# Fast edge path: one transposed load of the edge state, old state turned back on the tensor engine into PSUM, and the output bias preloaded by the scalar engine

A Trainium2 kernel in raw Bass, reviewed for correctness before it was run.

## The reference

~~~python
import numpy as np
import jax
import jax.numpy as jnp
def _softmax(x, axis=-1):
    return jax.nn.softmax(x, axis=axis)
def _gelu(x):
    return jax.nn.gelu(x, approximate=True)
def _silu(x):
    return jax.nn.silu(x)
def _sigmoid(x):
    return jax.nn.sigmoid(x)
def _layernorm(x, axis=-1, eps=1e-05):
    m = jnp.mean(x, axis=axis, keepdims=True)
    v = jnp.var(x, axis=axis, keepdims=True)
    return (x - m) / jnp.sqrt(v + eps)
def _scatter_add(tgt, idx, src, axis=0):
    return tgt.at[idx].add(src)
def _segment_sum(src, seg, n):
    return jax.ops.segment_sum(src, seg, n)
kernel_name = 'mk_gnn_resnorm_d1_gnn_r32_07449a'
def setup_inputs(seed: int=0):
    np.random.seed(seed)
    _w = jnp.asarray
    def _rec_inputs():
        import jax
        import jax.numpy as jnp
        _gk = jax.random.key(seed)
        x = -0.0003713 + 1 * jax.random.normal(jax.random.fold_in(_gk, 1), (3125, 128), jnp.float32)
        src = jax.random.randint(jax.random.fold_in(_gk, 2), (50000,), 0, 3125, jnp.int32)
        dst = jnp.minimum((3125 * jax.random.uniform(jax.random.fold_in(_gk, 3), (50000,)) ** 2.0).astype(jnp.int32), 99999)
        _o = jnp.argsort(dst, stable=True)
        src = src[_o]
        dst = dst[_o]
        edge_attr_4 = 0.000669165 + 0.999965 * jax.random.normal(jax.random.fold_in(_gk, 11), (50000, 4), jnp.float32)
        return (x, src, dst, edge_attr_4)
    x, src, dst, edge_attr_4 = _rec_inputs()
    def _L0_gnn_setup():
        import jax, jax.numpy as jnp
        import numpy as np
        N_NODES = 3125
        N_EDGES = 18750
        D = 128
        H = 256
        RAW = 4
        STEPS = 4
        EPS = 1e-05
        def _swish(v):
            return v * jax.nn.sigmoid(v)
        def _layernorm(v, g, b):
            m = jnp.mean(v, axis=-1, keepdims=True)
            var = jnp.var(v, axis=-1, keepdims=True)
            return (v - m) * jax.lax.rsqrt(var + EPS) * g + b
        key = jax.random.key(seed)
        ks = jax.random.split(key, 16)
        def w(k, shape, fan_in):
            return jax.random.normal(k, shape, dtype=jnp.float32) / np.sqrt(fan_in)
        x = jax.random.normal(ks[0], (N_NODES, D), dtype=jnp.float32)
        edge_index = jax.random.randint(ks[1], (2, N_EDGES), 0, N_NODES, dtype=jnp.int32)
        edge_attr_raw = jax.random.normal(ks[2], (N_EDGES, RAW), dtype=jnp.float32)
        return {'x': x, 'edge_index': edge_index, 'edge_attr_raw': edge_attr_raw, 'enc_W': w(ks[3], (RAW, D), RAW), 'enc_b': jnp.zeros((D,), jnp.float32), 'eW1': w(ks[4], (3 * D, H), 3 * D), 'eb1': jnp.zeros((H,), jnp.float32), 'eW2': w(ks[5], (H, D), H), 'eb2': jnp.zeros((D,), jnp.float32), 'eg': jnp.ones((D,), jnp.float32), 'ebeta': jnp.zeros((D,), jnp.float32), 'nW1': w(ks[6], (2 * D, H), 2 * D), 'nb1': jnp.zeros((H,), jnp.float32), 'nW2': w(ks[7], (H, D), H), 'nb2': jnp.zeros((D,), jnp.float32), 'ng': jnp.ones((D,), jnp.float32), 'nbeta': jnp.zeros((D,), jnp.float32)}
    _L0_gnn_all = _L0_gnn_setup()
    _L0_gnn_in = {k: v for k, v in _L0_gnn_all.items() if k in ('enc_W', 'enc_b', 'eW1', 'eb1', 'eW2', 'eb2', 'eg', 'ebeta', 'nW1', 'nb1', 'nW2', 'nb2', 'ng', 'nbeta')}
    del _L0_gnn_all
    return {'x': x, 'src': src, 'dst': dst, 'edge_attr_4': edge_attr_4, 'L0_gnn_enc_W': _L0_gnn_in['enc_W'], 'L0_gnn_enc_b': _L0_gnn_in['enc_b'], 'L0_gnn_eW1': _L0_gnn_in['eW1'], 'L0_gnn_eb1': _L0_gnn_in['eb1'], 'L0_gnn_eW2': _L0_gnn_in['eW2'], 'L0_gnn_eb2': _L0_gnn_in['eb2'], 'L0_gnn_eg': _L0_gnn_in['eg'], 'L0_gnn_ebeta': _L0_gnn_in['ebeta'], 'L0_gnn_nW1': _L0_gnn_in['nW1'], 'L0_gnn_nb1': _L0_gnn_in['nb1'], 'L0_gnn_nW2': _L0_gnn_in['nW2'], 'L0_gnn_nb2': _L0_gnn_in['nb2'], 'L0_gnn_ng': _L0_gnn_in['ng'], 'L0_gnn_nbeta': _L0_gnn_in['nbeta']}
def reference(x, src, dst, edge_attr_4, L0_gnn_enc_W, L0_gnn_enc_b, L0_gnn_eW1, L0_gnn_eb1, L0_gnn_eW2, L0_gnn_eb2, L0_gnn_eg, L0_gnn_ebeta, L0_gnn_nW1, L0_gnn_nb1, L0_gnn_nW2, L0_gnn_nb2, L0_gnn_ng, L0_gnn_nbeta):
    import jax
    import jax.numpy as jnp
    def _L0_gnn_ref(x, edge_index, edge_attr_raw, enc_W, enc_b, eW1, eb1, eW2, eb2, eg, ebeta, nW1, nb1, nW2, nb2, ng, nbeta):
        import jax, jax.numpy as jnp
        import numpy as np
        N_NODES = 3125
        N_EDGES = 18750
        D = 128
        H = 256
        RAW = 4
        STEPS = 4
        EPS = 1e-05
        def _swish(v):
            return v * jax.nn.sigmoid(v)
        def _layernorm(v, g, b):
            m = jnp.mean(v, axis=-1, keepdims=True)
            var = jnp.var(v, axis=-1, keepdims=True)
            return (v - m) * jax.lax.rsqrt(var + EPS) * g + b
        src = edge_index[0]
        dst = edge_index[1]
        edge_attr = _swish(edge_attr_raw @ enc_W + enc_b)
        for _ in range(STEPS):
            e_in = jnp.concatenate([edge_attr, x[src], x[dst]], axis=-1)
            e_upd = _layernorm(_swish(e_in @ eW1 + eb1) @ eW2 + eb2, eg, ebeta)
            edge_attr = edge_attr + e_upd
            agg = jax.ops.segment_sum(edge_attr, dst, num_segments=N_NODES)
            n_in = jnp.concatenate([x, agg], axis=-1)
            x = x + _layernorm(_swish(n_in @ nW1 + nb1) @ nW2 + nb2, ng, nbeta)
        return x
    edge_index = jnp.stack([src, dst])
    x = _layernorm(x + _L0_gnn_ref(x, edge_index, edge_attr_4, L0_gnn_enc_W, L0_gnn_enc_b, L0_gnn_eW1, L0_gnn_eb1, L0_gnn_eW2, L0_gnn_eb2, L0_gnn_eg, L0_gnn_ebeta, L0_gnn_nW1, L0_gnn_nb1, L0_gnn_nW2, L0_gnn_nb2, L0_gnn_ng, L0_gnn_nbeta), axis=-1)
    return x
_drawn_inputs = setup_inputs
def setup_inputs(seed=0):
    import zlib
    import numpy as np
    out = dict(_drawn_inputs(seed))
    spreads = {'L0_gnn_enc_b': (0.0, 0.1),
     'L0_gnn_eb1': (0.0, 0.1),
     'L0_gnn_eb2': (0.0, 0.1),
     'L0_gnn_eg': (1.0, 0.2),
     'L0_gnn_ebeta': (0.0, 0.1),
     'L0_gnn_nb1': (0.0, 0.738),
     'L0_gnn_nb2': (0.0, 0.487),
     'L0_gnn_ng': (1.0, 0.2),
     'L0_gnn_nbeta': (0.0, 0.1)}
    factors = {}
    for name, (base, spread) in spreads.items():
        noise = np.random.default_rng([zlib.crc32(name.encode()), seed]).standard_normal(out[name].shape)
        drawn = base * np.exp(spread * noise) if base else spread * noise
        out[name] = jnp.asarray(drawn.astype(out[name].dtype))
    for name, factor in factors.items():
        out[name] = (out[name] * factor).astype(out[name].dtype)
    return out
~~~

## The kernel before

This version passed the check below.

Parts that the change does not touch are left out, as marked.

~~~python
from contextlib import ExitStack
import concourse.bass as bass
from concourse import mybir
F32, F16, F8, I32 = mybir.dt.float32, mybir.dt.float16, mybir.dt.float8e4, mybir.dt.int32
ALU = mybir.AluOpType
ACT = mybir.ActivationFunctionType
AX = mybir.AxisListType
ds = bass.ds
P = 128
N, E = 3125, 50000
D, H, RAW, STEPS, EPS = 128, 256, 4, 4, 1e-5
TPG = 4
GE = TPG * P
G1 = -(-E // GE)
NT = -(-N // P)
NPAD = NT * P
G2 = (E + NT * (GE - 1)) // GE
G2 += G2 % 2
LAST = E - (G1 - 1) * GE
CH = 5
NCH = NT // CH
CW = CH * P
EP, EC = 125, 400
R = 4
R8 = 8
R12 = 12
LAG = 4
EARLY = 4
SHIFTS = (16, 24, 32, 40, 48)
HALF_N = P // 2
HALF_E = GE // 2
SORT = 15616
SCRATCH = SORT + GE * 12
ARENA = SCRATCH + 4400
RSQRT_SEED = float(0x5F3759DF)
NEWTON = 3
NEWTON_OPS = 2 + 3 * NEWTON
def build_program(nc, x_in, src_in, dst_in, attr_in, enc_W, enc_b, eW1, eb1, eW2, eb2, eg, ebeta,
                  nW1, nb1, nW2, nb2, ng, nbeta, out):
    ctx = ExitStack()
    with ctx:
        def sb(name, shape, dt):
            return ctx.enter_context(nc.sbuf_tensor(name, shape, dt))
        def sem(name):
            return ctx.enter_context(nc.semaphore(name))
        def dram(name, shape, dt):
            return nc.dram_tensor(name, shape, dt, kind="Internal").ap()
# ... lines 48 to 101 left out
            return v if dt == F32 else v.bitcast(dt)
        hh = [take(GE, F16).rearrange("p (k e) -> p k e", k=2) for _ in range(2)]
        hl = [take(GE, F16).rearrange("p (k e) -> p k e", k=2) for _ in range(2)]
        sq = [take(GE) for _ in range(2)]
        st_in = [take(GE, F16).rearrange("p (t c) -> p t c", t=TPG) for _ in range(R8)]
        st_out = [take(GE, F16).rearrange("p (t c) -> p t c", t=TPG) for _ in range(R)]
        gu = [take(GE) for _ in range(R)]
        e_new = [take(GE) for _ in range(R)]
        rows_at = cut[0]
        rows = [take(TPG * H, F16).rearrange("p (t c) -> p t c", t=TPG) for _ in range(R)]
        q_at = cut[0]
        q_win = [take(H, F16) for _ in range(R)]
        eT = [take(GE, F16).rearrange("p (k e) -> p k e", k=2) for _ in range(R)]
        both = [take(GE // 2) for _ in range(R12)]
        oh = [x[:, 0:GE // 4].bitcast(F8) for x in both]
        oht = [x[:, GE // 4:GE // 2].bitcast(F8) for x in both]
        nv = [take(2 * TPG) for _ in range(2)]
        rs = [take(2 * TPG) for _ in range(2)]
        nt = [take(2 * TPG) for _ in range(2)]
        xf = [take(CW).rearrange("p (t f) -> p t f", t=CH) for _ in range(2)]
        stn = [take(8) for _ in range(2)]
        nvn = take(8)
        ntn = take(8)
        bst = take(CH * 6).rearrange("p (t s) -> p t s", t=CH)
        bag = take(CH * 2).rearrange("p (t s) -> p t s", t=CH)
        vf = take(CH)
        nvf = [take(CH) for _ in range(2)]
        nmf = [take(CH) for _ in range(2)]
        ntf = take(CH)
# ... lines 131 to 183 left out
        g_fill = gtake(8 * 8, I32)
        g_stage = [gtake(8, I32) for _ in range(2)]
        g_spos = [gtake(2, I32)[:, 0:1] for _ in range(2)]
        g2 = arena[:, SORT:SCRATCH].bitcast(I32)
        g_all = g2[0:G2, 0:GE * 8].rearrange("p (e w) -> p e w", w=8)
        g_attr2 = g2[0:G2, GE * 8:GE * 12].rearrange("p (e w) -> p e w", w=RAW)
        psum = ctx.enter_context(nc.psum_tensor("psum", [P, 8, 512], F32))
        def ps_h(k):
            return psum[:, 2 * k:2 * k + 2, :]
        def ps_v(k):
            return psum[:, 4 + k, :]
        ps_t = psum[:, 6, :].bitcast(F16)
        ps_a = psum[:, 7, :]
        def nothing(*unused):
            pass
        class Sems:
            def __init__(self, prefix):
                self.prefix, self.made = prefix, {}
            def __call__(self, name):
                if name not in self.made:
                    self.made[name] = sem(f"{self.prefix}_{name}")
                return self.made[name]
        SU = Sems("setup")
        GS = Sems("general")
        Z = Sems("init")
        ES = Sems("edge")
        ND = Sems("node")
# ... lines 211 to 232 left out
        def setup_sp(sp):
# ... lines 234 to 275 left out
            sp.wait_ge(SU("relrow"), 16)
            sp.wait_ge(SU("cols"), 4)
            sp.wait_ge(SU("weights"), 1)
            sp.wait_ge(SU("xcopy"), 1)
            sp.sem_inc(phase, 1)
        NW = 16 * (15 + 2 * TPG)
# ... lines 282 to 297 left out
        def setup_pool(pool):
            pool.memset(d_int[:, :], 1 << 20).then_inc(SU("pads"), 1)
            pool.memset(s_int[:, :], 0).then_inc(SU("pads"), 1)
            pool.memset(enc_bd[:, :, :], 0.0).then_inc(SU("zeroed"), 1)
            pool.memset(ones16[:, :], 1.0).then_inc(SU("const"), 1)
            pool.memset(ident32[:, :], 0.0).then_inc(SU("ident"), 1)
            pool.iota(part_iota[:, :], pattern=[[0, 1]], base=0, channel_multiplier=1,
                      allow_small_or_imprecise_dtypes=True).then_inc(SU("const"), 1)
            pool.iota(part_int[:, :], pattern=[[0, 1]], base=0, channel_multiplier=1).then_inc(SU("const"), 1)
            pool.iota(node_iota[:, :], pattern=[[1, P]], base=0, channel_multiplier=0,
                      allow_small_or_imprecise_dtypes=True).then_inc(SU("const"), 1)
            pool.wait_ge(SU("ident"), 1)
            pool.affine_select(out=ident32[:, :], in_=ident32[:, :], compare_op=ALU.not_equal, fill=1.0,
# ... lines 311 to 339 left out
        def setup_dve(dve):
# ... lines 341 to 414 left out
            dve.wait_ge(SU("relT"), 1)
            dve.tensor_copy(rel_all[:, :, 0:G2], psum[:, 2, :].rearrange("p (t g) -> p t g", t=TPG)[:, :, 0:G2]).then_inc(SU("cols"), 1)
            dve.wait_ge(SU("srcT"), 1)
            dve.tensor_copy(idx_all[:, :, :].rearrange("p g t -> p t g"),
                            psum[:, 3, :].rearrange("p (t g) -> p t g", t=TPG)[:, :, 0:G2]).then_inc(SU("cols"), 1)
            dve.wait_ge(SU("winT"), 1)
            dve.tensor_copy(win[0:1, 0:G2], psum[0:1, 0, 128:128 + G2]).then_inc(SU("cols"), 1)
            dve.tensor_scalar(half_win[0:1, :, 0:G2], psum[0:1, 0, 2 * P:4 * P].rearrange("a (h g) -> a h g", h=2)[:, :, 0:G2], 2.0, None, ALU.mult).then_inc(SU("cols"), 1)
            dve.wait_ge(SU("w"), NW)
            done(dve.tensor_copy(w1_hi[:, :], tmpw[:, 0:H]))
            done(dve.tensor_tensor(w1_lo[:, :], tmpw[:, 0:H], w1_hi[:, :], ALU.subtract))
            w2 = tmpv[:, 0:2 * D].rearrange("p (k f) -> p k f", k=2)
            def centre(w, cols):
                done(dve.tensor_reduce(cols, w, AX.X, ALU.add))
                done(dve.tensor_scalar(cols, cols, -1.0 / D, None, ALU.mult))
# ... lines 430 to 533 left out
        class Groups:
            U = R
            def __init__(self, S, lo, hi):
                self.S, self.lo, self.hi = S, lo, hi
            def loop(self, eng, body, back, ahead):
                U = self.U
# ... lines 540 to 555 left out
        class Init:
# ... lines 557 to 563 left out
            def sp(self, sp):
# ... lines 565 to 581 left out
                def store_state(g):
# ... lines 583 to 585 left out
                    sp.wait_ge(S("lo"), count(g))
                    sp.dma_start(state[g, :, :], st0[g % R].rearrange("p t c -> p (t c)")).then_inc(S(f"st{g % R}"), 16)
                def store_tables(t):
                    if t not in self.tiles:
# ... lines 590 to 599 left out
                for j in range(R):
                    g = max(x for x in here if x % R == j)
                    sp.wait_ge(S(f"st{j}"), ring(g))
                    sp.wait_ge(S(f"oh{j}"), ring(g))
                for j in range(2):
                    if self.tiles:
                        sp.wait_ge(S(f"tab{j}"), 16 * len(range(j, NT, 2)))
                sp.wait_ge(S("deg"), self.hi)
            def pe(self, pe):
                S, here, count, ring = self.S, self.here, self.count, self.ring
                def turn(g):
                    if g not in here:
                        return
                    pe.wait_ge(S(f"at{g % R}"), ring(g))
                    if g - 2 in here:
                        pe.wait_ge(S("atlo"), count(g - 2))
                    pe.transpose(psum[0:TPG * RAW + 1, g % 2, 0:P], at_in[g % R], ident32[:, :]).then_inc(S("atT"), 1)
                def encode(g):
# ... lines 618 to 622 left out
                    pe.matmul(psum[:, 2 + g % 2, :], at16[g % 2][0:96, :], enc16[:, :],
                              start=True, stop=True).then_inc(S("encm"), 1)
                def counts(g):
                    if g not in here:
# ... lines 627 to 640 left out
                def project(t):
# ... lines 642 to 648 left out
                    pe.matmul(psum[:, 7, 0:H], ones16[:, :], p_bias[:, :], start=False, stop=True,
                              skip_group_check=True).then_inc(S("tab_pq"), 1)
                pe.wait_ge(S("one"), R + 2)
                turn(self.lo)
# ... lines 653 to 660 left out
            def act(self, act):
# ... lines 662 to 678 left out
                def high(g):
# ... lines 680 to 683 left out
                    if g - R in here:
                        act.wait_ge(S(f"st{k}"), ring(g - R))
                    act.copy(st0[k][:, :, 0:D], e0[k].rearrange("p (t f) -> p t f", t=TPG)).then_inc(S("hi"), 1)
                def nodes_turned(t):
                    if t not in self.tiles:
                        return
                    act.wait_ge(S("tab_turn"), t + 1)
                    act.copy(xT_all[:, t * P:(t + 1) * P], psum[:, 6, 0:P]).then_inc(S("tab_xT"), 1)
                def tables_high(t):
                    if t not in self.tiles:
                        return
                    act.wait_ge(S("tab_pq"), t + 1)
                    if t >= 2:
                        act.wait_ge(S(f"tab{t % 2}"), 16 * (t // 2))
                    act.copy(pq0[t % 2][:, :, 0, :], psum[:, 7, :].rearrange("p (k h) -> p k h", k=2)).then_inc(S("tab_hi"), 1)
                act.wait_ge(S("one"), R + 2)
                turned(self.lo)
# ... lines 701 to 715 left out
            def dve(self, dve):
                S, here, count, ring = self.S, self.here, self.count, self.ring
                def matrices_of(g):
# ... lines 719 to 721 left out
                    if g - R in here:
                        dve.wait_ge(S(f"oh{k}"), ring(g - R))
                        dve.wait_ge(S("degm"), count(g - R))
                    dve.tensor_tensor(oh0[k].rearrange("p (t n) -> p t n", t=TPG),
                                      node_iota[:, :].unsqueeze(1).to_broadcast([P, TPG, P]),
                                      rel_all[:, :, g:g + 1].to_broadcast([P, TPG, P]), ALU.is_equal, saturate=False).then_inc(S("oh"), 1)
                    dve.wait_ge(S(f"rb{k}"), ring(g))
                    dve.tensor_scalar(oht0[k], rel_b[k], part_cmp[:, :], None, ALU.is_equal, saturate=False).then_inc(S("oht"), 1)
                def add_counts(g):
                    if g not in here:
# ... lines 732 to 735 left out
                    dve.wait_ge(S("degm"), count(g))
                    dve.tensor_tensor(degree[:, ds(w, P)], degree[:, ds(w, P)], psum[:, 4 + g % 2, 0:P], ALU.add).then_inc(S("deg"), 1)
                def low_attributes(g):
                    if g not in here:
# ... lines 740 to 765 left out
        class Edge(Groups):
            U = R8
            def __init__(self, S, lo, hi, wide, per_step):
                super().__init__(S, lo, hi)
                self.wide, self.per_step = wide, per_step
            def last_step(self, s):
                return isinstance(s, int) and s == STEPS - 1
            def ring(self, s, i, off, r=R):
                return s * len(range(off % r, self.per_step, r)) + i * (self.U // r) + off // r + 1
            def gathered(self, s, g):
# ... lines 776 to 785 left out
            def sp(self, sp, s):
                S = self.S
                c = lambda g: s * self.per_step + g + 1
                here = range(self.lo, self.hi)
                def load(g):
# ... lines 791 to 793 left out
                    if g - R8 in here:
                        sp.wait_ge(S("new"), c(g - R8))
                        sp.wait_ge(S("transposed"), c(g - R8))
                    sp.dma_start(st_in[k8].rearrange("p t c -> p (t c)"), state[g, :, :]).then_inc(S(f"st{k8}"), 16)
                    if g - R in here:
                        sp.wait_ge(S("h"), c(g - R))
# ... lines 800 to 811 left out
                def store(g):
# ... lines 813 to 815 left out
                    sp.wait_ge(S("el"), c(g))
                    sp.dma_start(state[g, :, :], st_out[k].rearrange("p t c -> p (t c)")).then_inc(S(f"out{k}"), 16)
                for g in range(self.lo - 3, self.hi + LAG + 3):
                    load(g + 3)
                    load_sum(g - LAG)
                    store(g - LAG - 3)
                if s < STEPS - 1:
                    for j in range(R):
                        g = max(x for x in here if x % R == j)
                        sp.wait_ge(S(f"out{j}"), 16 * self.ring(s, 0, g))
                sp.wait_ge(S("added"), c(self.hi - 1))
                fence(sp)
            def fast_sp(self, sp, s, tables_or_result):
                S = self.S
                c = lambda g, s=s: s * G1 + g + 1
                latest = lambda g, ring: max(x for x in range(G1) if x % ring == g % ring)
                def load_state(g, s):
                    k8 = g % R8
                    if g >= R8:
                        sp.wait_ge(S("new"), c(g - R8, s))
                    elif s:
                        sp.wait_ge(S("new"), c(latest(g, R8), s - 1))
                    if s:
                        sp.wait_ge(S(f"out{g % R}"), 16 * self.ring(s - 1, 0, g))
                    sp.dma_start(st_in[k8].rearrange("p t c -> p (t c)"), state[g, :, :]).then_inc(S(f"st{k8}"), 16)
                def load_matrices(g, s):
                    if g >= R:
                        sp.wait_ge(S("h"), c(g - R, s))
                    elif s:
                        sp.wait_ge(S("h"), c(latest(g, R), s - 1))
                    if g >= R12:
                        sp.wait_ge(S("sum"), c(g - R12, s))
                    elif s:
                        sp.wait_ge(S("sum"), c(latest(g, R12), s - 1))
                    k = g % R
                    sp.dma_start(eT[k], state[g, :, :].rearrange("p (t c) -> (p t) c", t=TPG), transpose=True).then_inc(S(f"et{k}"), 16)
                    sp.dma_start(both[g % R12], matrices[g, :, :]).then_inc(S(f"oh{g % R}"), 16)
                def load_rows(g):
                    k = g % R
                    for h in range(2):
                        w = sp.value_load(half_win[0:1, h, g:g + 1], min_val=0, max_val=2 * (N - HALF_N))
                        sp.dma_start(q_win[k][:, h * H:(h + 1) * H],
                                     q_table.rearrange("n (s e) -> (n s) e", s=2)[ds(w, P), :]).then_inc(S(f"q{k}"), 16)
                def store(g):
                    sp.wait_ge(S("el"), c(g))
                    sp.dma_start(state[g, :, :], st_out[g % R].rearrange("p t c -> p (t c)")).then_inc(S(f"out{g % R}"), 16)
                for g in range(G1 + LAG + 6):
                    if g < G1:
# ... lines 864 to 875 left out
            def pool(self, pool, s):
                S = self.S
# ... lines 878 to 891 left out
            def pe_parts(self, pe, s):
                S, U = self.S, self.U
                c = lambda i, off: s * self.per_step + U * i + off + 1
                def turn(i, off):
                    if not self.has(i, off):
                        return
                    k8 = off % R8
                    pe.wait_ge(S(f"st{k8}"), 16 * self.ring(s, i, off, R8))
                    if self.has(i, off - 1):
                        pe.wait_ge(S("eT"), c(i, off - 1))
                    for p in range(2):
                        for t in range(TPG):
# ... lines 904 to 906 left out
                def hidden(i, off):
# ... lines 908 to 911 left out
                    if self.wide:
                        pe.wait_ge(S(f"q{k}"), 48 * self.ring(s, i, off))
                    else:
                        pe.wait_ge(S(f"oh{k}"), 16 * self.ring(s, i, off))
                        pe.wait_ge(S(f"q{k}"), 32 * self.ring(s, i, off))
                    if self.has(i, off - 2):
                        pe.wait_ge(S("hl"), c(i, off - 2))
# ... lines 919 to 930 left out
                                          start=h == 0, stop=False, skip_group_check=True)
                    pe.wait_ge(*self.gathered_dyn(s, i, off))
                    for t in range(TPG):
                        for half in range(2):
                            for p in range(2):
                                x = pe.matmul(ps_h(k2)[:, half, t * P:(t + 1) * P],
                                              rows[k][:, t, p * H + half * D:p * H + half * D + D], ident16[:, :],
                                              start=False, stop=False, skip_group_check=True)
                    x.then_inc(S("src"), 1)
                    if self.wide:
                        pe.wait_ge(S("eT"), c(i, off))
                    else:
                        pe.wait_ge(S(f"et{k}"), 16 * self.ring(s, i, off))
                    for half in range(2):
                        cols = slice(half * D, (half + 1) * D)
                        for w, p in ((w1_hi, 0), (w1_hi, 1), (w1_lo, 0)):
                            x = pe.matmul(ps_h(k2)[:, half, :], w[:, cols], eT[k2 if self.wide else k][:, p, :],
                                          start=False, stop=w is w1_lo, skip_group_check=True)
                    x.then_inc(S("h"), 1)
                def output(i, off):
                    if not self.has(i, off):
                        return
                    k2 = off % 2
                    if self.has(i, off - 2):
                        pe.wait_ge(S("gu"), c(i, off - 2))
                    pe.matmul(ps_v(k2), ones16[:, :], v_bias[:, :], start=True, stop=False, skip_group_check=True)
                    pe.wait_ge(S("hl"), c(i, off))
                    for t in range(TPG):
                        for half in range(2):
                            for h, w in ((hh, w2_hi), (hh, w2_lo), (hl, w2_hi)):
                                x = pe.matmul(ps_v(k2)[:, t * P:(t + 1) * P], h[k2][:, half, :].rearrange("c (q t) -> c t q", t=TPG)[:, t, :], w[:, half, :],
                                              start=False, stop=half == 1 and h is hl, skip_group_check=True)
                    x.then_inc(S("v"), 1)
                def node_sums(i, off):
                    if not self.has(i, off):
                        return
                    k = off % R
                    pe.wait_ge(S("el"), c(i, off))
                    if self.has(i, off - 1):
                        pe.wait_ge(S("added"), c(i, off - 1))
                    m = k if self.wide else off % R12
                    if self.wide:
                        pe.wait_ge(S(f"oh{k}"), 16 * self.ring(s, i, off))
                    fence(pe)
                    for t in range(TPG):
                        for p in range(2):
                            x = pe.matmul(ps_a[:, 0:P], st_out[k][:, t, p * D:(p + 1) * D], oh[m][:, t * P:(t + 1) * P],
                                          start=t == 0 and p == 0, stop=t == TPG - 1 and p == 1, skip_group_check=True)
                    x.then_inc(S("sum"), 1)
                return turn, hidden, output, node_sums
            def pe(self, pe, s):
                turn, hidden, output, node_sums = self.pe_parts(pe, s)
                turn(0, self.lo)
                turn(0, self.lo + 1)
                def body(i):
                    for j in range(self.U):
                        hidden(i, j)
                        if self.runs(i, j):
                            turn(i, j + 2)
                        output(i, j - 1)
                        node_sums(i, j - LAG - 3)
                self.loop(pe, body, back=LAG + 3, ahead=2)
            def fast_pe(self, pe, s, node):
                turn, hidden, output, node_sums = self.pe_parts(pe, s)
                node_hidden, node_output, node_tables_of = node.pe_parts(pe, s)
                if s:
                    pe.wait_ge(ND("plo"), NT * s)
                for g in range(G1):
                    hidden(0, g)
                    output(0, g - 1)
                    node_sums(0, g - LAG - 3)
                output(0, G1 - 1)
                node_sums(0, G1 - 7)
                node_hidden(0)
                node_sums(0, G1 - 6)
                node_hidden(1)
                node_sums(0, G1 - 5)
                pe.wait_ge(self.S("gu"), s * G1 + G1)
                node_output(0, nothing)
                node_sums(0, G1 - 4)
                node_hidden(2)
                node_sums(0, G1 - 3)
                node_output(1, nothing)
                node_sums(0, G1 - 2)
                node_hidden(3)
                node_sums(0, G1 - 1)
                node_output(2, nothing)
                pe.wait_ge(self.S("added"), s * G1 + G1)
                node_tables_of(0)
                node_output(3, nothing)
                node_tables_of(1)
                node_hidden(4)
# ... lines 1023 to 1026 left out
            def act_parts(self, act, s):
                S, U = self.S, self.U
                c = lambda i, off: s * self.per_step + U * i + off + 1
                def silu(i, off):
# ... lines 1031 to 1034 left out
                    if self.has(i, off - 2):
                        act.wait_ge(S("v"), c(i, off - 2))
                    act.activation(hh[k2], ps_h(k2), ACT.Silu).then_inc(S("hh"), 1)
                    act.activation(ps_h(k2), ps_h(k2), ACT.Silu).then_inc(S("h32"), 1)
                def squares(i, off):
                    if not self.has(i, off):
# ... lines 1041 to 1052 left out
                def turned(i, off):
# ... lines 1054 to 1059 left out
                    act.copy(eT[k2].rearrange("c k (q t) -> c k t q", t=TPG),
                             ps_t[:, :].rearrange("c (k t q) -> c k t q", k=2, t=TPG)).then_inc(S("eT"), 1)
                def high(i, off):
                    if not self.has(i, off):
                        return
                    k = off % R
                    act.wait_ge(S("new"), c(i, off))
                    if self.has(i, off - R):
                        act.wait_ge(S("sum"), c(i, off - R))
                        if not self.last_step(s):
                            act.wait_ge(S(f"out{k}"), 16 * self.ring(s, i, off - R))
                    elif not self.wide and s:
                        act.wait_ge(S(f"out{k}"), 16 * self.ring(s - 1, 0, max(x for x in range(G1) if x % R == k)))
                    act.copy(st_out[k][:, :, 0:D], e_new[k].rearrange("p (t f) -> p t f", t=TPG)).then_inc(S("eh"), 1)
                return silu, turned, squares, high
            def act(self, act, s):
                silu, turned, squares, high = self.act_parts(act, s)
                turned(0, self.lo)
                turned(0, self.lo + 1)
                def body(i):
                    for j in range(self.U):
                        silu(i, j)
                        if self.runs(i, j):
                            turned(i, j + 2)
                        squares(i, j - 1)
                        high(i, j - LAG - 1)
                self.loop(act, body, back=LAG + 1, ahead=2)
            def fast_act(self, act, s, node):
                silu, turned, squares, high = self.act_parts(act, s)
                node_hidden, node_output, node_tables_of, normalise = node.act_parts(act, s)
                for g in range(G1):
                    silu(0, g)
                    squares(0, g - 1)
                    high(0, g - LAG - 1)
                squares(0, G1 - 1)
                high(0, G1 - 5)
                node_hidden(0)
                high(0, G1 - 4)
                node_hidden(1)
                high(0, G1 - 3)
                node_output(0, nothing)
                high(0, G1 - 2)
                node_hidden(2)
                high(0, G1 - 1)
                node_output(1, nothing)
                node_hidden(3)
# ... lines 1106 to 1116 left out
            def dve_slots(self, dve, s):
                S, U = self.S, self.U
                c = lambda i, off: s * self.per_step + U * i + off + 1
                def low(i, off):
                    if not self.has(i, off):
                        return
                    k2 = off % 2
                    dve.wait_ge(S("hh"), c(i, off))
                    dve.wait_ge(S("h32"), c(i, off))
                    if self.has(i, off - 2):
                        dve.wait_ge(S("v"), c(i, off - 2))
                    dve.scalar_tensor_tensor(hl[k2], ps_h(k2), 1.0, hh[k2], ALU.mult, ALU.subtract).then_inc(S("hl"), 1)
                def gains(i, off):
                    if not self.has(i, off):
                        return
                    k, k2 = off % R, off % 2
                    dve.wait_ge(S("sq"), c(i, off))
                    if self.has(i, off - R):
                        dve.wait_ge(S("scaled"), c(i, off - R))
                    dve.tensor_tensor(gu[k].rearrange("p (t f) -> p t f", t=TPG), ps_v(k2).rearrange("p (t f) -> p t f", t=TPG),
                                      g_row[:, :].unsqueeze(1).to_broadcast([P, TPG, D]), ALU.mult).then_inc(S("gu"), 1)
                def root(i, off, a, b):
                    off = off // 2 * 2
                    if not self.has(i, off):
                        return
                    pair = off // 2 % 2
                    if a == 0:
                        dve.wait_ge(S("sq"), c(i, off + 1))
                        if self.has(i, off - 4):
                            dve.wait_ge(S("scaled"), c(i, off - 3))
                    newton(dve, nv[pair], rs[pair], nt[pair], S("newton"), self.newton_base(s, i, off), a, b)
                def scale(i, off, t):
                    if not self.has(i, off):
                        return
                    k, k8, pair, n = off % R, off % R8, off // 2 % 2, TPG * (off % 2) + t
                    if t == 0:
                        dve.wait_ge(S("newton"), self.newton_base(s, i, off) + NEWTON_OPS)
                        dve.wait_ge(S("gu"), c(i, off))
                        dve.wait_ge(S(f"st{k8}"), 16 * self.ring(s, i, off, R8))
                        if self.has(i, off - R):
                            dve.wait_ge(S("el"), c(i, off - R))
                    x = dve.scalar_tensor_tensor(e_new[k][:, t * P:(t + 1) * P], gu[k][:, t * P:(t + 1) * P],
                                                 rs[pair][:, n:n + 1], st_in[k8][:, t, D:2 * D], ALU.mult, ALU.add)
                    if t == TPG - 1:
                        x.then_inc(S("scaled"), 1)
                def add_old(i, off):
                    if not self.has(i, off):
                        return
                    k, k8 = off % R, off % R8
                    dve.wait_ge(S("scaled"), c(i, off))
                    e3 = e_new[k].rearrange("p (t f) -> p t f", t=TPG)
                    dve.scalar_tensor_tensor(e3, e3, 1.0, st_in[k8][:, :, 0:D], ALU.mult, ALU.add).then_inc(S("new"), 1)
                def low_new(i, off):
                    if not self.has(i, off):
                        return
                    k = off % R
                    dve.wait_ge(S("eh"), c(i, off))
                    dve.scalar_tensor_tensor(st_out[k][:, :, D:2 * D], e_new[k].rearrange("p (t f) -> p t f", t=TPG), 1.0,
                                             st_out[k][:, :, 0:D], ALU.mult, ALU.subtract).then_inc(S("el"), 1)
                def window(i, off):
                    if self.has(i, off):
                        return dve.value_load(win[0:1, ds(U * i + off, 1)], min_val=0, max_val=N - P)
                def add_window(i, off, w):
# ... lines 1180 to 1183 left out
                    dve.wait_ge(S("sum"), c(i, off))
                    dve.tensor_tensor(agg[:, ds(w, P)], agg[:, ds(w, P)], ps_a[:, 0:P], ALU.add).then_inc(S("added"), 1)
                def slot(i, j):
                    w = window(i, j - LAG - 3)
# ... lines 1188 to 1255 left out
        HALF = CW // 2
        QUARTERS = [(half, m) for half in range(2) for m in range(2)]
# ... lines 1258 to 1263 left out
        class Node:
            def __init__(self, S, update, tables, final):
                self.S, self.update, self.tables, self.final = S, update, tables, final
            def counts(self, s, c):
                return s * NCH + c, s * NCH + c
            def schedule(self, hidden, output, tables):
                hidden(0)
                for c in range(NCH):
# ... lines 1272 to 1280 left out
            def sp(self, sp, s):
                S = self.S
# ... lines 1283 to 1304 left out
            def pe_parts(self, pe, s):
                S = self.S
                def hidden(c):
                    if not self.update:
                        return
                    a, _ = self.counts(s, c)
                    for j, (half, m) in enumerate(QUARTERS):
# ... lines 1312 to 1316 left out
                        x.then_inc(S("hid"), 1)
                def output(c, after):
                    if not self.update:
                        return after()
                    a, _ = self.counts(s, c)
                    if c:
                        pe.wait_ge(S("scaled"), a)
                    for t in range(CH):
                        pe.wait_ge(S("act1"), 4 * a + (2 if t < 2 else 4))
                        pe.matmul(ps_u(t), ones16[:, :], u_bias[:, :], start=True, stop=False, skip_group_check=True)
                        for k in range(2):
# ... lines 1328 to 1331 left out
                def tables(c):
# ... lines 1333 to 1345 left out
                    for t in range(CH):
# ... lines 1347 to 1354 left out
                        pe.matmul(ps_p(t)[:, 0:H], ones16[:, :], p_bias[:, :], start=False, stop=True,
                                  skip_group_check=True).then_inc(S("pq"), 1)
                return hidden, output, tables
            def act_parts(self, act, s):
                S = self.S
                def hidden(c):
                    if not self.update:
                        return
# ... lines 1363 to 1365 left out
                    for j, (half, m) in enumerate(QUARTERS):
                        act.wait_ge(S("hid"), 4 * a + j + 1)
                        act.activation(hN[c % 2][:, m, half * HALF:(half + 1) * HALF], ps_n(c, j), ACT.Silu,
                                       bias=nb1_col[:, m:m + 1]).then_inc(S("act1"), 1)
                def output(c, after):
                    if not self.update:
                        return after()
                    a, _ = self.counts(s, c)
                    if c >= 2:
                        act.wait_ge(S("usq"), a - 1)
                        act.wait_ge(S("scaled"), a - 1)
                    for t in range(CH):
                        act.wait_ge(S("u"), CH * a + max(t + 1, 4))
# ... lines 1379 to 1382 left out
                def tables(c):
# ... lines 1384 to 1386 left out
                    for part, tiles in enumerate((CH - 1, 1)):
                        act.wait_ge(S("xTp"), 2 * b + part + 1)
                        first = c * CW + part * (CH - 1) * P
                        act.copy(xT_all[:, first:first + tiles * P], psum[:, 3, 0:tiles * P]).then_inc(S("xT"), 1)
                    for t in range(CH):
                        act.wait_ge(S("pq"), CH * b + t + 1)
                        if c:
                            act.wait_ge(S(f"tab{t}"), 16 * b)
                        act.copy(pq[t][:, :, 0, :], ps_p(t).rearrange("p (k h) -> p k h", k=2)).then_inc(S("phi"), 1)
                def normalise(c):
                    if not self.final:
# ... lines 1398 to 1406 left out
            def dve_parts(self, dve, s):
                S = self.S
                def update(c, low):
# ... lines 1410 to 1417 left out
                    for t in range(CH):
                        x = dve.scalar_tensor_tensor(un[:, t, :], ps_u(t), nvn[:, t:t + 1], ng_row[:, :], ALU.mult, ALU.mult)
                    x.then_inc(S("scaled"), 1)
                    xc = x_all[:, c * CH:(c + 1) * CH, :]
                    dve.wait_ge(S("scaled"), a + 1)
                    dve.wait_ge(S("shifted"), a + 1)
                    if self.final:
                        dve.wait_ge(S("rooted"), c + 1)
                    dve.tensor_tensor(xc, xc, un, ALU.add).then_inc(S("xn"), 1)
                def shift(c):
                    a, _ = self.counts(s, c)
# ... lines 1429 to 1576 left out
_INS = ['x', 'src', 'dst', 'edge_attr_4', 'L0_gnn_enc_W', 'L0_gnn_enc_b', 'L0_gnn_eW1', 'L0_gnn_eb1',
        'L0_gnn_eW2', 'L0_gnn_eb2', 'L0_gnn_eg', 'L0_gnn_ebeta', 'L0_gnn_nW1', 'L0_gnn_nb1', 'L0_gnn_nW2',
        'L0_gnn_nb2', 'L0_gnn_ng', 'L0_gnn_nbeta']
def kernel(**inputs):
# ... lines 1581 to 1586 left out
    for name in _INS:
        a = _np.ascontiguousarray(inputs[name])
        arrays[f"in_{name}"] = a
        args.append(nc.dram_tensor(f"in_{name}", a.shape, _mybir.dt.from_np(a.dtype), kind="ExternalInput").ap())
    args.append(nc.dram_tensor("out_0", (N, D), _mybir.dt.float32, kind="ExternalOutput").ap())
# ... lines 1592 to 1595 left out
~~~

## The change

The fast path used to load each edge group's state twice, once plain for the residual and once transposed for the first matmul. It now loads only the transposed form, and identity matmuls turn it back and sum its high and low halves in PSUM bank 6, so one vector instruction per tile does both the scaling and the residual. The per-group bias matmul is replaced, from the third group of a step on, by a scalar-engine copy of a saved bias tile into the output bank, onto which the matmuls accumulate. The general path keeps its old scheme.

~~~diff
--- before.py
+++ after.py
@@ -110,12 +110,14 @@
         rows_at = cut[0]
         rows = [take(TPG * H, F16).rearrange("p (t c) -> p t c", t=TPG) for _ in range(R)]
         q_at = cut[0]
         q_win = [take(H, F16) for _ in range(R)]
-        eT = [take(GE, F16).rearrange("p (k e) -> p k e", k=2) for _ in range(R)]
+        eT = [take(GE, F16).rearrange("p (k e) -> p k e", k=2) for _ in range(2)]
+        old_T = [x.rearrange("p t c -> p (t c)").rearrange("p (k e) -> p k e", k=2) for x in st_in]
         both = [take(GE // 2) for _ in range(R12)]
         oh = [x[:, 0:GE // 4].bitcast(F8) for x in both]
         oht = [x[:, GE // 4:GE // 2].bitcast(F8) for x in both]
+        bias_full = take(GE)
         nv = [take(2 * TPG) for _ in range(2)]
         rs = [take(2 * TPG) for _ in range(2)]
         nt = [take(2 * TPG) for _ in range(2)]
         xf = [take(CW).rearrange("p (t f) -> p t f", t=CH) for _ in range(2)]
@@ -192,8 +194,9 @@
             return psum[:, 2 * k:2 * k + 2, :]
         def ps_v(k):
             return psum[:, 4 + k, :]
         ps_t = psum[:, 6, :].bitcast(F16)
+        ps_o = psum[:, 6, :]
         ps_a = psum[:, 7, :]
         def nothing(*unused):
             pass
         class Sems:
@@ -829,16 +832,15 @@
                 S = self.S
                 c = lambda g, s=s: s * G1 + g + 1
                 latest = lambda g, ring: max(x for x in range(G1) if x % ring == g % ring)
                 def load_state(g, s):
-                    k8 = g % R8
                     if g >= R8:
-                        sp.wait_ge(S("new"), c(g - R8, s))
+                        sp.wait_ge(S("old"), c(g - R8, s))
                     elif s:
-                        sp.wait_ge(S("new"), c(latest(g, R8), s - 1))
+                        sp.wait_ge(S("old"), c(latest(g, R8), s - 1))
                     if s:
                         sp.wait_ge(S(f"out{g % R}"), 16 * self.ring(s - 1, 0, g))
-                    sp.dma_start(st_in[k8].rearrange("p t c -> p (t c)"), state[g, :, :]).then_inc(S(f"st{k8}"), 16)
+                    sp.dma_start(old_T[g % R8], state[g, :, :].rearrange("p (t c) -> (p t) c", t=TPG), transpose=True).then_inc(S(f"st{g % R8}"), 16)
                 def load_matrices(g, s):
                     if g >= R:
                         sp.wait_ge(S("h"), c(g - R, s))
                     elif s:
@@ -846,10 +848,8 @@
                     if g >= R12:
                         sp.wait_ge(S("sum"), c(g - R12, s))
                     elif s:
                         sp.wait_ge(S("sum"), c(latest(g, R12), s - 1))
-                    k = g % R
-                    sp.dma_start(eT[k], state[g, :, :].rearrange("p (t c) -> (p t) c", t=TPG), transpose=True).then_inc(S(f"et{k}"), 16)
                     sp.dma_start(both[g % R12], matrices[g, :, :]).then_inc(S(f"oh{g % R}"), 16)
                 def load_rows(g):
                     k = g % R
                     for h in range(2):
@@ -939,29 +939,43 @@
                     x.then_inc(S("src"), 1)
                     if self.wide:
                         pe.wait_ge(S("eT"), c(i, off))
                     else:
-                        pe.wait_ge(S(f"et{k}"), 16 * self.ring(s, i, off))
+                        pe.wait_ge(S(f"st{off % R8}"), 16 * self.ring(s, i, off, R8))
                     for half in range(2):
                         cols = slice(half * D, (half + 1) * D)
                         for w, p in ((w1_hi, 0), (w1_hi, 1), (w1_lo, 0)):
-                            x = pe.matmul(ps_h(k2)[:, half, :], w[:, cols], eT[k2 if self.wide else k][:, p, :],
+                            x = pe.matmul(ps_h(k2)[:, half, :], w[:, cols], eT[k2][:, p, :] if self.wide else old_T[off % R8][:, p, :],
                                           start=False, stop=w is w1_lo, skip_group_check=True)
                     x.then_inc(S("h"), 1)
                 def output(i, off):
                     if not self.has(i, off):
                         return
                     k2 = off % 2
                     if self.has(i, off - 2):
                         pe.wait_ge(S("gu"), c(i, off - 2))
-                    pe.matmul(ps_v(k2), ones16[:, :], v_bias[:, :], start=True, stop=False, skip_group_check=True)
+                    if self.wide or off < 2:
+                        pe.matmul(ps_v(k2), ones16[:, :], v_bias[:, :], start=True, stop=False, skip_group_check=True)
+                    else:
+                        pe.wait_ge(S("bias"), s * (G1 - 2) + off - 1)
                     pe.wait_ge(S("hl"), c(i, off))
                     for t in range(TPG):
                         for half in range(2):
                             for h, w in ((hh, w2_hi), (hh, w2_lo), (hl, w2_hi)):
                                 x = pe.matmul(ps_v(k2)[:, t * P:(t + 1) * P], h[k2][:, half, :].rearrange("c (q t) -> c t q", t=TPG)[:, t, :], w[:, half, :],
                                               start=False, stop=half == 1 and h is hl, skip_group_check=True)
                     x.then_inc(S("v"), 1)
+                def old_state(i, off):
+                    if not self.has(i, off):
+                        return
+                    if self.has(i, off - 1):
+                        pe.wait_ge(S("new"), c(i, off - 1))
+                    for t in range(TPG):
+                        for p in range(2):
+                            x = pe.matmul(ps_o[:, t * P:(t + 1) * P],
+                                          old_T[off % R8][:, p, :].rearrange("c (q t) -> c t q", t=TPG)[:, t, :], ident16[:, :],
+                                          start=p == 0, stop=p == 1, skip_group_check=True)
+                    x.then_inc(S("old"), 1)
                 def node_sums(i, off):
                     if not self.has(i, off):
                         return
                     k = off % R
@@ -976,11 +990,11 @@
                         for p in range(2):
                             x = pe.matmul(ps_a[:, 0:P], st_out[k][:, t, p * D:(p + 1) * D], oh[m][:, t * P:(t + 1) * P],
                                           start=t == 0 and p == 0, stop=t == TPG - 1 and p == 1, skip_group_check=True)
                     x.then_inc(S("sum"), 1)
-                return turn, hidden, output, node_sums
+                return turn, hidden, output, old_state, node_sums
             def pe(self, pe, s):
-                turn, hidden, output, node_sums = self.pe_parts(pe, s)
+                turn, hidden, output, old_state, node_sums = self.pe_parts(pe, s)
                 turn(0, self.lo)
                 turn(0, self.lo + 1)
                 def body(i):
                     for j in range(self.U):
@@ -990,24 +1004,32 @@
                         output(i, j - 1)
                         node_sums(i, j - LAG - 3)
                 self.loop(pe, body, back=LAG + 3, ahead=2)
             def fast_pe(self, pe, s, node):
-                turn, hidden, output, node_sums = self.pe_parts(pe, s)
+                turn, hidden, output, old_state, node_sums = self.pe_parts(pe, s)
                 node_hidden, node_output, node_tables_of = node.pe_parts(pe, s)
                 if s:
                     pe.wait_ge(ND("plo"), NT * s)
+                else:
+                    pe.matmul(ps_v(0), ones16[:, :], v_bias[:, :], start=True, stop=True).then_inc(self.S("bias_row"), 1)
+                    pe.wait_ge(self.S("bias_row"), 2)
                 for g in range(G1):
                     hidden(0, g)
+                    old_state(0, g - LAG)
                     output(0, g - 1)
                     node_sums(0, g - LAG - 3)
                 output(0, G1 - 1)
+                old_state(0, G1 - 4)
                 node_sums(0, G1 - 7)
                 node_hidden(0)
+                old_state(0, G1 - 3)
                 node_sums(0, G1 - 6)
                 node_hidden(1)
+                old_state(0, G1 - 2)
                 node_sums(0, G1 - 5)
                 pe.wait_ge(self.S("gu"), s * G1 + G1)
                 node_output(0, nothing)
+                old_state(0, G1 - 1)
                 node_sums(0, G1 - 4)
                 node_hidden(2)
                 node_sums(0, G1 - 3)
                 node_output(1, nothing)
@@ -1086,11 +1108,21 @@
                 self.loop(act, body, back=LAG + 1, ahead=2)
             def fast_act(self, act, s, node):
                 silu, turned, squares, high = self.act_parts(act, s)
                 node_hidden, node_output, node_tables_of, normalise = node.act_parts(act, s)
+                S = self.S
+                def bias(g):
+                    act.wait_ge(S("gu"), s * G1 + g - 1)
+                    act.copy(ps_v(g % 2), bias_full).then_inc(S("bias"), 1)
+                if not s:
+                    act.wait_ge(S("bias_row"), 1)
+                    act.copy(bias_full, ps_v(0)).then_inc(S("bias_row"), 1)
+                    act.wait_ge(S("bias_row"), 2)
                 for g in range(G1):
                     silu(0, g)
                     squares(0, g - 1)
+                    if g >= 2:
+                        bias(g)
                     high(0, g - LAG - 1)
                 squares(0, G1 - 1)
                 high(0, G1 - 5)
                 node_hidden(0)
@@ -1131,9 +1163,9 @@
                         return
                     k, k2 = off % R, off % 2
                     dve.wait_ge(S("sq"), c(i, off))
                     if self.has(i, off - R):
-                        dve.wait_ge(S("scaled"), c(i, off - R))
+                        dve.wait_ge(S("scaled" if self.wide else "new"), c(i, off - R))
                     dve.tensor_tensor(gu[k].rearrange("p (t f) -> p t f", t=TPG), ps_v(k2).rearrange("p (t f) -> p t f", t=TPG),
                                       g_row[:, :].unsqueeze(1).to_broadcast([P, TPG, D]), ALU.mult).then_inc(S("gu"), 1)
                 def root(i, off, a, b):
                     off = off // 2 * 2
@@ -1142,26 +1174,30 @@
                     pair = off // 2 % 2
                     if a == 0:
                         dve.wait_ge(S("sq"), c(i, off + 1))
                         if self.has(i, off - 4):
-                            dve.wait_ge(S("scaled"), c(i, off - 3))
+                            dve.wait_ge(S("scaled" if self.wide else "new"), c(i, off - 3))
                     newton(dve, nv[pair], rs[pair], nt[pair], S("newton"), self.newton_base(s, i, off), a, b)
                 def scale(i, off, t):
                     if not self.has(i, off):
                         return
                     k, k8, pair, n = off % R, off % R8, off // 2 % 2, TPG * (off % 2) + t
                     if t == 0:
                         dve.wait_ge(S("newton"), self.newton_base(s, i, off) + NEWTON_OPS)
                         dve.wait_ge(S("gu"), c(i, off))
-                        dve.wait_ge(S(f"st{k8}"), 16 * self.ring(s, i, off, R8))
+                        if self.wide:
+                            dve.wait_ge(S(f"st{k8}"), 16 * self.ring(s, i, off, R8))
+                        else:
+                            dve.wait_ge(S("old"), c(i, off))
                         if self.has(i, off - R):
                             dve.wait_ge(S("el"), c(i, off - R))
-                    x = dve.scalar_tensor_tensor(e_new[k][:, t * P:(t + 1) * P], gu[k][:, t * P:(t + 1) * P],
-                                                 rs[pair][:, n:n + 1], st_in[k8][:, t, D:2 * D], ALU.mult, ALU.add)
+                    x = dve.scalar_tensor_tensor(e_new[k][:, t * P:(t + 1) * P], gu[k][:, t * P:(t + 1) * P], rs[pair][:, n:n + 1],
+                                                 st_in[k8][:, t, D:2 * D] if self.wide else ps_o[:, t * P:(t + 1) * P],
+                                                 ALU.mult, ALU.add)
                     if t == TPG - 1:
-                        x.then_inc(S("scaled"), 1)
+                        x.then_inc(S("scaled" if self.wide else "new"), 1)
                 def add_old(i, off):
-                    if not self.has(i, off):
+                    if not self.has(i, off) or not self.wide:
                         return
                     k, k8 = off % R, off % R8
                     dve.wait_ge(S("scaled"), c(i, off))
                     e3 = e_new[k].rearrange("p (t f) -> p t f", t=TPG)
~~~

## The check

The check is the build for the chip, then a run in the instruction-level simulator with its race detector on. The run must end, and the outputs must be finite and agree with the reference within bounds. The ways it can end:

A. it passes
B. a data race: two accesses to the same memory (SBUF, PSUM or DRAM) that nothing orders, a PSUM bank conflict among them
C. a semaphore race: a wait that different increments can meet, or an increment or clear that is not ordered with a wait and can change what the wait sees
D. deadlock or hang: instructions wait on each other for ever, whether the build finds the cycle, the simulator stops, or the run times out
E. NaN or inf turns up in an output or on the way
F. wrong values: finite, but they differ from the reference by more than the check allows
G. a read of memory that was never written or still holds another tile's data, or an access out of bounds
H. the build refuses the kernel: no space, an operand or instruction that the hardware rules do not allow, or a check of the builder such as low-precision accumulation
I. the chip stops the program with an error

## The review, before the run

**Layout.** `old_T` views each 1024-element fp16 `st_in` buffer as `[P, 2, 512]`, the shape `eT` had, and the transposing source is unchanged. Column e is q*4+t, and `old_state` picks it with `"c (q t) -> c t q"`. Its output `[q, c]` is high plus low of tile t, exact in fp32. Byte offsets from the old `eT` are multiples of 32, and all transposes stay on the SP stream.

**old_T ring (8).** `load_state(g)` waits `S("old")` at `c(g - R8, s)`. `old_state` follows `hidden` of the same group on PE, so this covers both readers, and DVE no longer reads the buffer in fast mode. `hidden` waits `st{off % R8}` at `16 * ring(..., R8)`, the formula DVE used before. Across steps the `out` wait precedes the load. The later store of the same DRAM rows follows `el`, hence `new`, hence `old`.

**Bank 6.** PE writes after `new(off-1)`; DVE reads after `old(off)`. `start=p == 0` clears bits for the whole bank, but each tile's two matmuls are adjacent, so earlier tiles keep their data. The bank map is partly hidden. `xT` uses bank 3, and the `max(t + 1, 4)` wait suggests `ps_u` in banks 4 and 5. That leaves 6 and 7, among others, for `ps_p`. Tables start only after `added` reaches the step's end, and the next step starts after `plo`, so reuse is ordered.

**Banks 4 and 5.** `bias(g)` waits gu at s*98+g-1, which is group g-2's `gains`; that implies `sq`. PE waits `bias` at s*96+off-1, and 96 increments per step match. Groups 0 and 1 run a full-bank `start=True` matmul, so every written bit is set. The Trainium skill's PSUM page says ScalarE writes leave those bits alone, so the later `start=False` matmuls add to the copied bias.

**bias_row.** PE increments first. ACT increments only after waiting for 1, and both then wait for 2. No increment can satisfy the wrong wait.

**new replaces scaled.** The last `scale` tile now increments `new`. `gains`, `root` and ACT `high` wait on it with the same counts. `add_old` returns early, so nothing increments twice.

**Cycles, steady state.** PE trip g needs `new(g-5)`, from DVE slot g-1 if `scale` lags by LAG. That needs `old(g-5)`, from PE trip g-1. ACT `bias(g)` needs gu(g-2), whose squares ran in ACT trip g-1. No loop closes.

**Cycles, tail.** PE issues old(94), sums(91), node_hidden(0), old(95), sums(92), node_hidden(1), old(96), sums(93), node_output(0), old(97). Visible ACT order needs only new(93) before its node_hidden(0) and new(94) before its node_hidden(1). `node_output(0)` needs `act1` of chunk 0 and no `scaled`. This closes unless hidden DVE code prepares an early chunk after a later `scale`.

**Space and operands.** `eT` gives back 1024 words and `bias_full` takes 512, so the arena use shrinks. The shared next-step signature of `load_matrices` suggests that `eT` and `both` were already kept clear of node buffers. `scale` has one PSUM tensor input. Padded edges carry the same finite state as before.

**Least trusted place.** At s=0, `pe.matmul(ps_v(0), ...)` and `act.copy(bias_full, ps_v(0))` run before any wait on an SP load. Init's DVE reads bank 4 for group 96, and its buffers may share the arena with `bias_full`. Previously PE's first write followed an SP DMA issued after `sp.wait_ge(S("deg"), self.hi)`. Safety now rests on an Init-to-edge barrier in omitted lines. SP's closing wait on `deg` and the existing `phase` semaphore make one likely. The next doubt is an omitted fast-path wait on `scaled`, perhaps in `squares`, which would hang.

A 0.67, B 0.12, C 0.02, D 0.08, E 0.01, F 0.05, G 0.02, H 0.02, I 0.01

Forecast: A

## The result

The version passed the check. It also gave the right result on a Trainium2 chip.

## Which parts matter

Each of these was run through the same check:

- the change without its part at lines 833 to 943 (from `k8 = g % R8`) of the kernel before: was refused by the build ("IndexError: list index out of range /   line 1522, in general_or_not: otherwise() /   line 1569, in fast: F1.fast_sp(sp, s, node_of(s).sp)")
- the change without its part at lines 1093 to 1163 (from `high(0, g - LAG - 1)`) of the kernel before: deadlocked ("DeadlockException: Deadlock detected! / simulate(): machine quiescent with 6 timeline(s) still parked — deadlock: /   core 0 I-16302: parked on SemWait { wait: SyncWait { sync_type: semaphore, id: 185, ant_name: Some("edge_old"), wait_mode: sem_ge_imm, wait_value: Some(1), wait_reg: None }, receive_overhead_ns: 0 }")

## Why

As far as the printed code shows, the version holds because each shared place keeps both a count that matches and an order between engines.

**Transposed ring of eight.** `old_T[off % R8]` is read twice on PE: by `hidden` in trip g, and by `old_state` four trips later, or after the loop for the last four groups. The load that reuses the slot waits `sp.wait_ge(S("old"), c(g - R8, s))`. Since `old_state` follows `hidden` in PE order, this wait covers both reads. Waiting on `h` instead would free the slot while `old_state` still needed it (not run).

The run without lines 833 to 943 kept the old loads beside the shortened ring. `load_matrices` then indexes `eT[k]` with k up to 3, but `eT` has two entries. That fits the IndexError, whose trace ends in `F1.fast_sp`. The run shows that the loads and the smaller `eT` belong together; it says nothing about ordering.

**Bank 6.** From a step's second group on, `old_state` overwrites `ps_o` only after `pe.wait_ge(S("new"), c(i, off - 1))`. The last `scale` tile raises `new`, and DVE reads only after `S("old")` for the same group. Each tile issues its `start=p == 0` matmul and its `stop=p == 1` matmul back to back, so a later tile's clearing of the bank's bits cannot break an earlier sum. Looping p outside t would let the last start clear the other tiles' bits, and their second halves would overwrite (not run).

**Preloaded bias.** G1 is 98. ACT calls `bias(g)` for g from 2 to 97, which is 96 increments a step. PE waits `s * (G1 - 2) + off - 1`, which is 1 for off = 2 in step 0. ACT copies only after gu reaches `s * G1 + g - 1`, the gains of group g-2, so the bank's last reader is done.

The matmuls add because groups 0 and 1 of each step still run a full-bank `start=True` matmul. The Trainium skill's PSUM page says ScalarE writes leave the written-bits alone, so those bits stay set for the rest of the loop. A `start=True` on the first output matmul of a later group would have lost the bias (not run).

**Saved bias tile.** PE raises `bias_row` to 1 and ACT to 2. PE waits for 2 before group 0 can overwrite bank 4, and ACT waits for 2 before it uses `bias_full`.

**The run that deadlocked.** Leaving out lines 1093 to 1163 removes the `bias(g)` call and the DVE edits. In code order, PE trip 3 runs `hidden(0, 3)`, skips `old_state(0, -1)`, and reaches `output(0, 2)`, which waits for bias to reach 1. Nothing raises it. The first `old_state` sits in trip 4, behind that wait. SP's `load_state` for group 8 waits for old to reach c(0), which is 1. This matches the printed wait on `edge_old` with value 1, since DVE's wait on `old` was among the removed lines. So SP waits for PE, and PE waits for a copy that ACT never issues. Only one of six parked timelines is printed, so the PE link is read from the code.

**Step tail.** `node_output(0)` stands before the last `old_state`. It needs `act1` of the first chunk, and before that the visible ACT order awaits `new` only up to group 93. The pass shows that no cycle closes there.

**Not settled.** What orders Init's last accesses before the first edge write lies in lines left out, and the clean race-detector run is the main evidence for it. The switch from `scaled` to `new` was never tested alone.

## On a chip

The simulator follows the written-bits by its own model, so a pass alone leaves open whether silicon adds onto a ScalarE-written bias; the Trainium skill's PSUM page says those writes leave the bits alone and that a mistake there gives wrong numbers without an error. Here the version also gave the right result on a Trainium2 chip.

## The review in hindsight

The forecast was right. The deciding steps were the counts and the bits: "PE waits `bias` at s*96+off-1, and 96 increments per step match", and the note that groups 0 and 1 still start the whole bank, so later matmuls add. The `old` wait was also shown to cover both readers of the transposed buffer.

The deadlock run agrees with that account of `bias`: without the copy PE cannot get past its third group's output, and SP then waits on `old`. The review did not follow this chain from ACT through PE to SP, though it did not need to.

Two checks stayed conditional. The tail check ended with "This closes unless hidden DVE code prepares an early chunk after a later `scale`", and the steady-state check assumed that `scale` lags by LAG. Those DVE lines are left out, so the review rightly left both open and gave D some weight. Its least trusted place, the first write of bank 4 after Init, proved harmless, but no visible line shows why.

## What to carry to other kernels

When a preload by another engine replaces the matmul that opens an accumulation, check that earlier matmuls (here a full-bank start) have set the written-bits and that no start and no 1- or 2-byte transpose on that bank since then has cleared them, and count the preload's increments per step against the consumer's wait. When one buffer takes over two roles, release it on the last of its readers and change its loads together with the ring's size. In a stall, look behind the printed wait: the run above parked SP on `edge_old`, while by code order the missing increment was the bias copy.
